# Reordering of the start-up phase: split weight loads, TensorE warm-up matmuls, first-chunk normalisation and denominator work moved between engines

A Trainium2 kernel in raw Bass, reviewed for correctness before it was run.

## The reference

~~~python
import numpy as np
import jax
import jax.numpy as jnp
def _softmax(x, axis=-1):
    return jax.nn.softmax(x, axis=axis)
def _gelu(x):
    return jax.nn.gelu(x, approximate=True)
def _silu(x):
    return jax.nn.silu(x)
def _sigmoid(x):
    return jax.nn.sigmoid(x)
def _layernorm(x, axis=-1, eps=1e-05):
    m = jnp.mean(x, axis=axis, keepdims=True)
    v = jnp.var(x, axis=axis, keepdims=True)
    return (x - m) / jnp.sqrt(v + eps)
def _scatter_add(tgt, idx, src, axis=0):
    return tgt.at[idx].add(src)
def _segment_sum(src, seg, n):
    return jax.ops.segment_sum(src, seg, n)
kernel_name = 'mk_seq_preln_d1_jaxref_r4_f11473'
def setup_inputs(seed: int=0):
    np.random.seed(seed)
    _w = jnp.asarray
    def _L0_attn_setup():
        import jax, jax.numpy as jnp
        import numpy as np
        D = 256
        H = 16
        HKV = 4
        HD = D // H
        L = 64
        EPS = 1e-06
        LN_EPS = 1e-05
        B, S = (2, 256)
        def _feat(x):
            return jax.nn.elu(x) + 1.0
        key = jax.random.key(seed)
        ks = jax.random.split(key, 8)
        w = lambda k, shape: jax.random.normal(k, shape, jnp.float32) * 0.02
        return {'x': jax.random.normal(ks[0], (B, S, D), jnp.float32), 'Wq': w(ks[1], (D, D)), 'bq': jnp.zeros((D,), jnp.float32), 'Wk': w(ks[2], (D, HKV * HD)), 'bk': jnp.zeros((HKV * HD,), jnp.float32), 'Wv': w(ks[3], (D, HKV * HD)), 'bv': jnp.zeros((HKV * HD,), jnp.float32), 'Wc': w(ks[4], (HKV * HD, L)), 'We': w(ks[5], (L, HKV * HD)), 'Wo': w(ks[6], (D, D)), 'bo': jnp.zeros((D,), jnp.float32), 'gamma': jnp.ones((D,), jnp.float32), 'beta': jnp.zeros((D,), jnp.float32)}
    _L0_attn_in = _L0_attn_setup()
    def _L0_ffn_setup():
        import jax, jax.numpy as jnp
        import numpy as np
        DIM = 256
        def _reference_tuple_inner(x, W_r, W_k, W_v, mu_r, mu_k):
            B, T, C = x.shape
            x_prev = jnp.concatenate([jnp.zeros((B, 1, C), x.dtype), x[:, :-1, :]], axis=1)
            xr = mu_r * x + (1.0 - mu_r) * x_prev
            xk = mu_k * x + (1.0 - mu_k) * x_prev
            r = jax.nn.sigmoid(jnp.einsum('btc,dc->btd', xr, W_r))
            k = jnp.einsum('btc,dc->btd', xk, W_k)
            k_act = jnp.square(jax.nn.relu(k))
            out = r * jnp.einsum('btc,dc->btd', k_act, W_v)
            new_state = x[:, -1, :]
            return (out, new_state)
        key = jax.random.key(seed)
        ks = jax.random.split(key, 6)
        B, T, C = (8, 512, DIM)
        x = jax.random.normal(ks[0], (B, T, C), dtype=jnp.float32)
        s = 1.0 / np.sqrt(C)
        W_r = jax.random.uniform(ks[1], (C, C), jnp.float32, -s, s)
        W_k = jax.random.uniform(ks[2], (C, C), jnp.float32, -s, s)
        W_v = jax.random.uniform(ks[3], (C, C), jnp.float32, -s, s)
        mu_r = jax.random.uniform(ks[4], (C,), jnp.float32)
        mu_k = jax.random.uniform(ks[5], (C,), jnp.float32)
        return {'x': x, 'W_r': W_r, 'W_k': W_k, 'W_v': W_v, 'mu_r': mu_r, 'mu_k': mu_k}
    _L0_ffn_in = _L0_ffn_setup()
    _d = {'L0_attn_x': _L0_attn_in['x'], 'L0_attn_Wq': _L0_attn_in['Wq'], 'L0_attn_bq': _L0_attn_in['bq'], 'L0_attn_Wk': _L0_attn_in['Wk'], 'L0_attn_bk': _L0_attn_in['bk'], 'L0_attn_Wv': _L0_attn_in['Wv'], 'L0_attn_bv': _L0_attn_in['bv'], 'L0_attn_Wc': _L0_attn_in['Wc'], 'L0_attn_We': _L0_attn_in['We'], 'L0_attn_Wo': _L0_attn_in['Wo'], 'L0_attn_bo': _L0_attn_in['bo'], 'L0_attn_gamma': _L0_attn_in['gamma'], 'L0_attn_beta': _L0_attn_in['beta'], 'L0_ffn_W_r': _L0_ffn_in['W_r'], 'L0_ffn_W_k': _L0_ffn_in['W_k'], 'L0_ffn_W_v': _L0_ffn_in['W_v'], 'L0_ffn_mu_r': _L0_ffn_in['mu_r'], 'L0_ffn_mu_k': _L0_ffn_in['mu_k']}
    _x0 = _d['L0_attn_x']
    _d['L0_attn_x'] = jax.random.normal(jax.random.fold_in(jax.random.key(seed), 1), (4, 1024, 256), dtype=_x0.dtype)
    del _x0
    return _d
def reference(L0_attn_x, L0_attn_Wq, L0_attn_bq, L0_attn_Wk, L0_attn_bk, L0_attn_Wv, L0_attn_bv, L0_attn_Wc, L0_attn_We, L0_attn_Wo, L0_attn_bo, L0_attn_gamma, L0_attn_beta, L0_ffn_W_r, L0_ffn_W_k, L0_ffn_W_v, L0_ffn_mu_r, L0_ffn_mu_k):
    def _L0_attn_ref(x, Wq, bq, Wk, bk, Wv, bv, Wc, We, Wo, bo, gamma, beta):
        import jax, jax.numpy as jnp
        import numpy as np
        D = 256
        H = 16
        HKV = 4
        HD = D // H
        L = 64
        EPS = 1e-06
        LN_EPS = 1e-05
        B, S = (2, 256)
        def _feat(x):
            return jax.nn.elu(x) + 1.0
        b, s, _ = x.shape
        residual = x
        q = x @ Wq + bq
        k = x @ Wk + bk
        v = x @ Wv + bv
        k = k @ Wc @ We
        v = v @ Wc @ We
        q = q.reshape(b, s, H, HD).transpose(0, 2, 1, 3)
        k = k.reshape(b, s, HKV, HD).transpose(0, 2, 1, 3)
        v = v.reshape(b, s, HKV, HD).transpose(0, 2, 1, 3)
        rep = H // HKV
        k = jnp.repeat(k, rep, axis=1)
        v = jnp.repeat(v, rep, axis=1)
        qf = _feat(q)
        kf = _feat(k)
        kv = jnp.einsum('bhsf,bhsd->bhsfd', kf, v)
        kv_cum = jnp.cumsum(kv, axis=2)
        num = jnp.einsum('bhsf,bhsfd->bhsd', qf, kv_cum)
        den = jnp.einsum('bhsf,bhsf->bhs', qf, jnp.cumsum(kf, axis=2))[..., None] + EPS
        o = num / den
        o = o.transpose(0, 2, 1, 3).reshape(b, s, D)
        o = o @ Wo + bo
        y = residual + o
        mu = jnp.mean(y, axis=-1, keepdims=True)
        var = jnp.var(y, axis=-1, keepdims=True)
        return (y - mu) / jnp.sqrt(var + LN_EPS) * gamma + beta
    def _L0_ffn_ref(x, W_r, W_k, W_v, mu_r, mu_k):
        import jax, jax.numpy as jnp
        import numpy as np
        DIM = 256
        def _reference_tuple_inner(x, W_r, W_k, W_v, mu_r, mu_k):
            B, T, C = x.shape
            x_prev = jnp.concatenate([jnp.zeros((B, 1, C), x.dtype), x[:, :-1, :]], axis=1)
            xr = mu_r * x + (1.0 - mu_r) * x_prev
            xk = mu_k * x + (1.0 - mu_k) * x_prev
            r = jax.nn.sigmoid(jnp.einsum('btc,dc->btd', xr, W_r))
            k = jnp.einsum('btc,dc->btd', xk, W_k)
            k_act = jnp.square(jax.nn.relu(k))
            out = r * jnp.einsum('btc,dc->btd', k_act, W_v)
            new_state = x[:, -1, :]
            return (out, new_state)
        return _reference_tuple_inner(x, W_r, W_k, W_v, mu_r, mu_k)[0]
    x = L0_attn_x
    x = x + _L0_attn_ref(_layernorm(x, axis=-1), L0_attn_Wq, L0_attn_bq, L0_attn_Wk, L0_attn_bk, L0_attn_Wv, L0_attn_bv, L0_attn_Wc, L0_attn_We, L0_attn_Wo, L0_attn_bo, L0_attn_gamma, L0_attn_beta)
    x = x + _L0_ffn_ref(_layernorm(x, axis=-1), L0_ffn_W_r, L0_ffn_W_k, L0_ffn_W_v, L0_ffn_mu_r, L0_ffn_mu_k)
    return x
_drawn_inputs = setup_inputs
def setup_inputs(seed=0):
    import zlib
    import numpy as np
    out = dict(_drawn_inputs(seed))
    spreads = {'L0_attn_bq': (0.0, 2.0),
     'L0_attn_bk': (0.0, 2.0),
     'L0_attn_bv': (0.0, 0.8),
     'L0_attn_bo': (0.0, 0.522),
     'L0_attn_gamma': (1.0, 0.2),
     'L0_attn_beta': (0.0, 0.1)}
    factors = {'L0_attn_Wq': 8.0,
     'L0_attn_Wk': 8.0,
     'L0_attn_Wv': 8.0,
     'L0_attn_Wc': 8.0,
     'L0_attn_We': 8.0,
     'L0_attn_Wo': 8.0,
     'L0_ffn_W_r': 6.348,
     'L0_ffn_mu_r': 8.0}
    for name, (base, spread) in spreads.items():
        noise = np.random.default_rng([zlib.crc32(name.encode()), seed]).standard_normal(out[name].shape)
        drawn = base * np.exp(spread * noise) if base else spread * noise
        out[name] = jnp.asarray(drawn.astype(out[name].dtype))
    for name, factor in factors.items():
        out[name] = (out[name] * factor).astype(out[name].dtype)
    return out
~~~

## The kernel before

This version passed the check below.

Parts that the change does not touch are left out, as marked.

~~~python
from contextlib import ExitStack
import numpy as np
import concourse.bass as bass
from concourse import mybir
P = 128
ALU = mybir.AluOpType
ACT = mybir.ActivationFunctionType
F32 = mybir.dt.float32
AX_X = mybir.AxisListType.X
LN_EPS = 1e-5
DEN_EPS = 1e-6
def build(nc, x, wq, bq, wk, bk, wv, bv, wc, we, wo, bo, gamma, beta, w_r, w_k, w_v, mu_r, mu_k, out):
    NB, S, D = x.shape
    NC = S // P
    KD = D // P
    G, HD = 4, 16
    KV = G * HD
    HALF = P // 2
    T = NB * P
    XBUF, SLOTS = 3, 6
    assert D == 256 and NB == 4 and KV == wk.shape[1] and NC >= 4
    def chunk_at(dram, n):
        return dram[:, n * P:(n + 1) * P, :].rearrange("b t d -> t b d")
    with ExitStack() as ctx:
        def sb(name, *shape):
            return ctx.enter_context(nc.sbuf_tensor(name, [P, *shape], F32))
        def pair(name, *shape):
            return [sb(f"{name}{i}", *shape) for i in range(2)]
        def sem(name):
            return ctx.enter_context(nc.semaphore(name))
        def bank(name, *shape):
            return ctx.enter_context(nc.psum_tensor(name, [P, *shape], F32))
        def flat(t):
            names = "abcd"[:len(t.shape) - 1]
            return t[:] if len(names) == 1 else t[:].rearrange(f"p {' '.join(names)} -> p ({' '.join(names)})")
# ... lines 36 to 77 left out
        stats1, mv1, rstd1 = sb("stats1", NB, 6), sb("mv1", NB, 2), sb("rstd1", NB)
        stats2, mv2, rstd2, neg_mean2, nbias2 = sb("stats2", NB, 6), sb("mv2", NB, 2), sb("rstd2", NB), sb("neg_mean2", NB), sb("nbias2", NB)
        zT, dz = sb("zT", KD, NB, P + 1), sb("dz", KD, NB, P)
        xk, xr = sb("xk", KD, NB, P), sb("xr", KD, NB, P)
        k_act, tanh_r, out_tok = sb("k_act", 2, T), sb("tanh_r", 2, 512), sb("out_tok", NB, D)
        ffn_in = [view(xk, 0, KD, D), view(xk, KD * D, KD, D), view(xr, 0, KD, D)]
        wq_in = view(xr, KD * D, KD, D)
        wkvT, bkv_lhs = view(k_act, 0, 2, D), view(k_act, 2 * D, 2, P)
        wk_in, wv_in = view(k_act, 2 * D + 2 * P, KD, KV), view(k_act, 2 * D + 2 * P + KD * KV, KD, KV)
        kv_in, q_in, ffn_w_in, rows_in = sem("kv_weights_in"), sem("q_weights_in"), sem("ffn_weights_in"), sem("rows_in")
        wq_ready, out_stored, x_loaded = sem("wq_ready"), [sem(f"out_stored{i}") for i in range(2)], [sem(f"x_loaded{i}") for i in range(XBUF)]
        pool_link, pool_const, dve_const, bias_lhs = sem("pool_link"), sem("pool_const"), sem("dve_const"), sem("bias_lhs")
        prep_ps, prep_sb, ffn_w_ps, ffn_w_sb = sem("prep_ps"), sem("prep_sb"), sem("ffn_weights_ps"), sem("ffn_weights_ready")
        s_st0, s_rs0, s_nb0, s_a, s_xb, s_ab = (
            sem("stats0_done"), sem("rstd0_done"), sem("nbias0_ready"), sem("a_ready"), sem("xbeta_ready"), sem("abo_ready"))
        s_aT_ps, s_aT, s_q_ps, s_nq, s_eq, s_qf = (
            sem("aT_ps"), sem("aT_ready"), sem("q_ps"), sem("negq"), sem("expq"), sem("qf_ready"))
        s_kv_ps, s_kv, s_ek, s_ekm, s_kf, s_vh, s_vp = (
            sem("kv_ps"), sem("kv_ready"), sem("expk"), sem("expk_min"), sem("kf_ready"), sem("v_half_ready"), sem("v_heads_ready"))
# ... lines 97 to 103 left out
        s_st2, s_rs2, s_nb2, s_z = sem("stats2_done"), sem("rstd2_done"), sem("nbias2_ready"), sem("z_ready")
        s_zT_ps, s_zcar, s_zT, s_dz, s_xk, s_xr = (
            sem("zT_ps"), sem("zshift_ready"), sem("zT_ready"), sem("dz_ready"), sem("xk_ready"), sem("xr_ready"))
        s_last = sem("last_out_ready")
        s_k_ps, s_rl, s_ka, s_r_ps, s_th, s_v_ps, s_gt, s_out = (
            sem("k_ps"), sem("relu_ready"), sem("kact_ready"), sem("r_ps"), sem("tanh_ready"), sem("v_ps"),
            sem("gated_ready"), sem("out_ready"))
        LAST = NC - 1
        block = ctx.enter_context(nc.Block())
        kv_loads = [(wk_in[:], wk.rearrange("(k p) n -> p k n", p=P)), (wv_in[:], wv.rearrange("(k p) n -> p k n", p=P)),
                    (wc_in[0:64, :], wc), (we_in[0:64, :], we),
                    (bkv_col[0:64, 0:1], bk.rearrange("(n o) -> n o", o=1)),
                    (bkv_col[0:64, 1:2], bv.rearrange("(n o) -> n o", o=1))]
        q_loads = [(wq_in[:], wq.rearrange("(k p) n -> p k n", p=P))]
        q_loads += [(bq_col[32 * g:32 * g + 32, :], bq[64 * g:64 * g + 64].rearrange("(a m) -> m a", a=2)) for g in range(G)]
        ffn_loads = [(dst[:], w.rearrange("(k p) n -> p k n", p=P))
                     for w, dst in ((w_r, ffn_in[0]), (w_k, ffn_in[1]), (w_v, ffn_in[2]))]
        row_loads = [(dst[:], v.partition_broadcast(P)) for v, dst in ((bo, bo_bc), (beta, beta_bc), (gamma, gamma_bc))]
        row_loads += [(wo_sb[32 * g:32 * g + 32, :, :], wo[64 * g:64 * g + 64, :].rearrange("(a m) n -> m a n", a=2))
                      for g in range(G)]
        row_loads += [(dst[:], v.rearrange("(k p) -> p k", p=P)) for v, dst in ((mu_r, mu_r_col), (mu_k, mu_k_col))]
        KV_IN, Q_IN, FFN_IN, ROWS_IN = (16 * len(part) for part in (kv_loads, q_loads, ffn_loads, row_loads))
        x_value = lambda n: 16 * (n // XBUF) + 16
        @block.sync
        def _(sp):
            def load(n):
                if n >= XBUF:
                    sp.wait_ge(s_xb, n - XBUF + 1)
                    sp.wait_ge(s_a, 4 * (n - XBUF) + 4)
                sp.dma_start(x_in[n % XBUF][:], chunk_at(x, n)).then_inc(x_loaded[n % XBUF], 16)
            def store(m):
                for i in range(2):
                    if m < LAST:
                        sp.wait_ge(s_out, 2 * m + i + 1)
                    else:
                        sp.wait_ge(s_last, i + 1)
                    sp.dma_start(chunk_at(out, m)[:, 2 * i:2 * i + 2, :],
                                 out_tok[:, 2 * i:2 * i + 2, :]).then_inc(out_stored[i], 16)
            load(0)
            with nc.allow_non_contiguous_dma(reason="bias and mixing vectors, one element a partition"):
                for dst, src in kv_loads:
                    sp.dma_start(dst, src).then_inc(kv_in, 16)
                load(1)
                for dst, src in ffn_loads:
                    sp.dma_start(dst, src).then_inc(ffn_w_in, 16)
                for dst, src in row_loads:
                    sp.dma_start(dst, src).then_inc(rows_in, 16)
                load(2)
            for n in range(XBUF, NC):
                load(n)
                if n >= 5:
                    store(n - 5)
            for m in range(NC - 5, NC):
                store(m)
            for i in range(2):
                sp.wait_ge(out_stored[i], 16 * NC)
        @block.gpsimd
        def _(pool):
            PL = nc.gpsimd
            links = [0]
            def link(ins):
                links[0] += 1
                ins.then_inc(pool_link, 1)
                pool.wait_ge(pool_link, links[0])
            def rstd(dst, mv, done, value):
                PL.tensor_tensor(dst[:], mv[:, :, 1], ln_eps[:], ALU.add).then_inc(done, 1)
                pool.wait_ge(done, value)
                PL.tensor_tensor(dst[:], dst[:], neg_half[:], ALU.pow).then_inc(done, 1)
            def scale_and_bias(n, mv, neg_mean, dst, nbias, stats_done, done, bias_done):
                pool.wait_ge(stats_done, 8 * n + 8)
                PL.tensor_tensor(neg_mean[:], mv[:, :, 0], neg_one[:], ALU.mult).then_inc(bias_done, 1)
                rstd(dst, mv, done, 2 * n + 1)
                pool.wait_ge(done, 2 * n + 2)
                pool.wait_ge(bias_done, 2 * n + 1)
                PL.tensor_tensor(nbias[:], neg_mean[:], dst[:], ALU.mult).then_inc(bias_done, 1)
            def norm_x(n):
                if n >= 1:
                    pool.wait_ge(s_a, 4 * n)
                scale_and_bias(n, mv0, neg_mean0, rstd0, nbias0, s_st0, s_rs0, s_nb0)
            def first_norm(m):
                pool.wait_ge(s_st1, 8 * m + 8)
                if m >= 1:
                    pool.wait_ge(s_x2, 4 * m)
                rstd(rstd1, mv1, s_rs1, 2 * m + 1)
            def second_norm(m):
                if m >= 1:
                    pool.wait_ge(s_z, 4 * m)
                scale_and_bias(m, mv2, neg_mean2, rstd2, nbias2, s_st2, s_rs2, s_nb2)
            def add_bo(n):
                pool.wait_ge(s_a, 4 * n + 4)
                if n >= 2:
                    pool.wait_ge(s_y, 2 * n - 2)
                PL.tensor_tensor(abo_tok[n % 2][:], a_tok[n % 2][:], bo_bc[:].unsqueeze(1).to_broadcast([P, NB, D]),
                                 ALU.add).then_inc(s_ab, 1)
            def add_beta(n):
                if n >= 2:
                    pool.wait_ge(s_x2, 4 * n - 4)
                pool.wait_ge(x_loaded[n % XBUF], x_value(n))
                PL.tensor_tensor(xb_tok[n % 2][:], x_in[n % XBUF][:], beta_bc[:].unsqueeze(1).to_broadcast([P, NB, D]),
                                 ALU.add).then_inc(s_xb, 1)
            def denominator_terms(n):
                pool.wait_ge(s_ks, 4 * n + 4)
                pool.wait_ge(s_qf, 2 * n + 2)
                if n >= 1:
                    pool.wait_ge(s_den_ps, n)
                PL.tensor_tensor(prod[:], qf[n % 2][:], flat(ksum[n % 2]).unsqueeze(1).to_broadcast([P, 2, T]),
                                 ALU.mult).then_inc(s_prod, 1)
            def token_difference(m):
                for k in range(KD):
                    pool.wait_ge(s_zT, 2 * m + k + 1)
                    if m >= 1:
                        pool.wait_ge(s_xr, 2 * m - 1 + k)
                    PL.tensor_tensor(dz[:, k], zT[:, k, :, 1:P + 1], zT[:, k, :, 0:P], ALU.subtract).then_inc(s_dz, 1)
            def finish(m):
                for i in range(2):
                    pool.wait_ge(s_gt, 2 * m + i + 1)
                    if m >= 1:
                        pool.wait_ge(out_stored[i], 16 * m)
                    PL.tensor_tensor(out_tok[:, 2 * i:2 * i + 2, :], tanh_r[:, i].rearrange("p (b d) -> p b d", b=2),
                                     x2_tok[m % 3][:, 2 * i:2 * i + 2, :], ALU.add).then_inc(s_out, 1)
            def step(c):
                n, m, f = c + 1, c - 1, c - 2
                if f >= 0:
                    token_difference(f)
                if n + 1 < NC:
                    norm_x(n + 1)
                if c == 0:
                    pool.wait_ge(rows_in, ROWS_IN)
                    add_bo(0)
                    add_beta(0)
                if m >= 0:
                    first_norm(m)
                add_bo(n)
                add_beta(n)
                if m >= 0:
                    second_norm(m)
                denominator_terms(n)
                if f >= 0:
                    finish(f)
            def finale(c):
                m, f = c - 1, c - 2
                token_difference(f)
                first_norm(m)
                second_norm(m)
                first_norm(c)
                token_difference(m)
# ... lines 250 to 263 left out
            PL.memset(neg_half[:], -0.5).then_inc(pool_const, 1)
            pool.wait_ge(pool_const, 1)
            norm_x(0)
            link(PL.memset(causal[:], 1.0))
# ... lines 268 to 274 left out
                last = PL.affine_select(out=rows, in_=rows, compare_op=ALU.not_equal, fill=1.0, base=0,
                                        pattern=[[-8, 2], [-1, 8], [0, HD]], channel_multiplier=1)
                if b < NB - 1:
                    link(last)
            last.then_inc(pool_const, 1)
            pool.wait_ge(pool_const, 2)
            PL.memset(zT[:], 0.0).then_inc(pool_const, 1)
            pool.wait_ge(pool_const, 3)
            norm_x(1)
            denominator_terms(0)
            for c in range(LAST):
                step(c)
            finale(LAST)
        @block.tensor
        def _(pe):
            mm, tr = nc.tensor.matmul, nc.tensor.transpose
            def transpose_a(n, k, free):
                pe.wait_ge(s_a, 4 * n + 4)
                if free is not None:
                    pe.wait_ge(*free)
                bk_ = (x2, x0)[k]
                for b in range(NB):
                    last = tr(bk_[:, b * P:(b + 1) * P], a_tok[n % 2][:, b, k * P:(k + 1) * P], ident[:])
                last.then_inc(s_aT_ps, 1)
            def keys_values(n):
                pe.wait_ge(s_aT, 2 * n + 2)
# ... lines 301 to 304 left out
                last.then_inc(s_kv_ps, 1)
            def queries(n, a, bk_):
                for k in range(KD):
                    last = mm(bk_[:, :], wq_sb[:, k, a, :], aT[:, k, :], start=(k == 0), stop=(k == KD - 1))
                last.then_inc(s_q_ps, 1)
            def keys_transposed(n):
                pe.wait_ge(s_kf, 2 * n + 2)
                for b in range(NB):
                    last = tr(x2[:, b * P:(b + 1) * P], kf[:, b, :, :, :], ident[:])
                last.then_inc(s_kT_ps, 1)
            def state_increments(n):
                pe.wait_ge(s_vh, n + 1)
                pe.wait_ge(s_qf, 2 * n + 1 if n else 2)
                for b in range(NB):
                    for g in range(G):
                        last = mm(x0[32 * g:32 * g + 32, 32 * b:32 * b + 32], kf[:, b, g, :, :],
                                  v_half[:, b, :, HD * g:HD * g + HD], start=True, stop=True, skip_group_check=True)
                last.then_inc(s_dS_ps, 1)
            def denominators(n):
                pe.wait_ge(s_prod, n + 1)
                for b in range(NB):
                    mm(x0[32 * b:32 * b + 32, 0:P], eps_cols[:], ones[:], start=True, stop=False, skip_group_check=True)
                for a in range(2):
                    for b in range(NB):
                        last = mm(x0[32 * b:32 * b + 32, 0:P], head_cols[:, a, :], prod[:, a, b * P:(b + 1) * P],
                                  start=False, stop=(a == 1), skip_group_check=True)
                last.then_inc(s_den_ps, 1)
            def spread_reciprocals(n, banks):
                pe.wait_ge(s_rden, n + 1)
# ... lines 334 to 338 left out
                last.then_inc(s_rb_ps, 1)
            def scores(c, b):
                if b == 0:
                    pe.wait_ge(s_kT, 2 * c + 2)
                    pe.wait_ge(s_qf, 2 * c + 2)
                    if c:
                        pe.wait_ge(s_pr, 8 * c)
# ... lines 346 to 413 left out
            def step(c):
# ... lines 415 to 480 left out
                if f >= 0:
                    pe.wait_ge(s_kT, 2 * n + 2)
                    mix_v(f, 1, x2)
                scores(n, 0)
            def finale(c):
                m, f = c - 1, c - 2
                pe.wait_ge(s_rden, c + 1)
# ... lines 488 to 537 left out
                mix_k(c, 1, z1)
                pe.wait_ge(s_th, 2 * m + 1)
                mix_r(c, 0, z2)
                pe.wait_ge(s_th, 2 * m + 2)
                mix_r(c, 1, z3)
                pe.wait_ge(s_gt, 2 * m + 1)
                mix_v(c, 0, x1)
                pe.wait_ge(s_gt, 2 * m + 2)
                mix_v(c, 1, ps_y)
            pe.wait_ge(pool_link, 2)
            for _ in range(14):
                mm(z3[:, 0:P], ident[:], ident[:], start=True, stop=True)
            pe.wait_ge(pool_const, 1)
            pe.wait_ge(kv_in, KV_IN)
            tr(z0[0:64, 0:64], wc_in[0:64, :], ident[0:64, 0:64])
            for i, w in enumerate((wk_in, wv_in)):
                for k in range(KD):
                    last = tr(z1[0:64, i * D + k * P:i * D + (k + 1) * P], w[:, k, :], ident[:])
            last.then_inc(prep_ps, 1)
            pe.wait_ge(prep_sb, 1)
            mm(z0[0:64, 128:128 + KV], wcT[0:64, :], we_in[0:64, :], start=True, stop=True).then_inc(prep_ps, 1)
            transpose_a(0, 0, None)
            transpose_a(0, 1, None)
            pe.wait_ge(prep_sb, 2)
            pe.wait_ge(bias_lhs, 1)
            for i in range(2):
                for k in range(KD):
                    mm(ps_y[:, (k * 2 + i) * KV:(k * 2 + i + 1) * KV], wkvT[0:64, i, k * P:(k + 1) * P],
                       cewe[0:64, :], start=True, stop=True)
            for i in range(2):
                last = mm(ps_y[:, 256 + i * KV:256 + (i + 1) * KV], bkv_lhs[0:64, i, :], cewe[0:64, :],
                          start=True, stop=True)
            last.then_inc(prep_ps, 1)
            pe.wait_ge(prep_sb, 3)
            keys_values(0)
            pe.wait_ge(wq_ready, 1)
            queries(0, 0, x1)
            pe.wait_ge(s_kv, 2)
            queries(0, 1, x0)
            keys_transposed(0)
            state_increments(0)
            pe.wait_ge(pool_const, 2)
            pe.wait_ge(s_tail, 1)
            denominators(0)
            scores(0, 0)
            pe.wait_ge(rows_in, ROWS_IN)
            for c in range(LAST):
                step(c)
            finale(LAST)
        @block.scalar
        def _(act):
            AC = nc.scalar
            def copy(dst, src, **kw):
                return AC.activation(dst, src, ACT.Copy, **kw)
            def a_out(n):
                if n >= 1:
                    act.wait_ge(s_q_ps, 2 * n)
                for k, bk_ in ((0, x2), (1, x0)):
                    act.wait_ge(s_aT_ps, 2 * n + k + 1)
                    copy(aT[:, k, :], bk_[:, :]).then_inc(s_aT, 1)
            def keys(n):
                act.wait_ge(s_kv, 2 * n + 1)
                if n >= 1:
                    act.wait_ge(s_kf, 2 * n)
                AC.activation(ek[:], kb[:], ACT.Exp).then_inc(s_ek, 1)
                act.wait_ge(s_kv, 2 * n + 2)
                copy(v_half[0:HALF, :, 0, :], v_half[0:HALF, :, 1, :]).then_inc(s_vh, 1)
            def queries(n, a, bk_):
                act.wait_ge(s_q_ps, 2 * n + a + 1)
                if n >= 1:
                    act.wait_ge(s_qf, 2 * n - 1 + a)
                AC.activation(eq[:, a, :], bk_[:, :], ACT.Relu, bias=neg_bq[:, a:a + 1], scale=-1.0).then_inc(s_nq, 1)
                act.wait_ge(s_nq, 2 * n + a + 1)
                AC.activation(eq[:, a, :], eq[:, a, :], ACT.Exp, scale=-1.0).then_inc(s_eq, 1)
            def values(n):
                act.wait_ge(s_kv, 2 * n + 2)
# ... lines 614 to 620 left out
            def state_blocks(n):
                act.wait_ge(s_tail, n + 1)
                for u in range(2):
                    for j in range(2):
                        copy(state[:, (2 * n + 1 + u) % SLOTS, :, j, :], tail[n % 2][:, :, u, :],
                             scale=row_mask[:, j:j + 1]).then_inc(s_state, 1)
            def keys_transposed(n):
                act.wait_ge(s_ks, 4 * n + 4)
                if n >= 2:
                    act.wait_ge(s_sc, 8 * n - 8)
                for j in range(2):
                    copy(kfT[n % 2][:, :, j, :], x2[:, :].rearrange("p (r s) -> p r s", s=HALF),
                         scale=row_mask[:, j:j + 1]).then_inc(s_kT, 1)
            def reciprocals(n):
                act.wait_ge(s_rb_ps, n + 1)
                if n >= 2:
                    act.wait_ge(s_oT, 4 * n - 4)
                copy(rden_bc[n % 2][:].rearrange("p b a t -> p b (a t)"), ps_z[:, :, 0:2 * P]).then_inc(s_rb, 1)
            def normalise_x(n):
                act.wait_ge(x_loaded[n % XBUF], x_value(n))
                act.wait_ge(s_nb0, 2 * n + 2)
                if n >= 2:
                    act.wait_ge(s_aT_ps, 2 * n - 2)
                    act.wait_ge(s_ab, n - 1)
                for b in range(NB):
# ... lines 646 to 669 left out
            def gate_r(m, i, bk_):
                act.wait_ge(s_r_ps, 2 * m + i + 1)
                if m >= 1:
                    act.wait_ge(s_out, 2 * m - 1 + i)
                AC.activation(tanh_r[:, i, :], bk_[:, :], ACT.Tanh, scale=0.5).then_inc(s_th, 1)
            def step(c):
                n, m, f = c + 1, c - 1, c - 2
                if f >= 0:
# ... lines 678 to 680 left out
                if c == 0:
                    act.wait_ge(ffn_w_ps, 1)
                    copy(flat(wrT), x1[:, :]).then_inc(ffn_w_sb, 1)
                if n + 1 < NC:
                    normalise_x(n + 1)
# ... lines 686 to 693 left out
                if c == 0:
                    act.wait_ge(ffn_w_ps, 2)
                    copy(flat(wkT), x1[:, :]).then_inc(ffn_w_sb, 1)
                if f >= 0:
                    channel_k(f, 0, x1)
                    channel_k(f, 1, x0)
                if c == 0:
                    act.wait_ge(ffn_w_ps, 3)
                    copy(flat(wvT), x1[:, :], scale=0.5).then_inc(ffn_w_sb, 1)
                keys_transposed(n)
                if m >= 0:
                    normalise_z(m)
            def finale(c):
                m, f = c - 1, c - 2
                act.wait_ge(s_rb_ps, c + 1)
                act.wait_ge(s_oT, 4 * c - 4)
                for b, bk_ in ((0, ps_y), (1, x2), (2, x0), (3, x1)):
                    copy(rden_bc[c % 2][:, b].rearrange("p a t -> p (a t)"), bk_[:, 0:2 * P]).then_inc(s_rb, 1)
                shift_z(f, x0, x1)
                channel_k(f, 0, z0)
# ... lines 714 to 720 left out
                gate_r(m, 0, z2)
                normalise_z(c)
                gate_r(m, 1, z3)
                shift_z(c, x0, x2)
                channel_k(c, 0, z0)
                channel_k(c, 1, z1)
                gate_r(c, 0, z2)
                gate_r(c, 1, z3)
            with nc.allow_non_contiguous_dma(reason="bias and mixing vectors, one element a partition"):
                for dst, src in q_loads:
                    act.dma_start(dst, src).then_inc(q_in, 16)
            act.wait_ge(q_in, Q_IN)
            for k in range(KD):
                last = copy(wq_sb[:, k, :, :].rearrange("p a (g m) -> p a g m", g=G),
                            wq_in[:, k, :].rearrange("p (g a m) -> p a g m", g=G, a=2))
            last.then_inc(wq_ready, 1)
            act.wait_ge(prep_ps, 1)
            copy(wcT[0:64, :], z0[0:64, 0:64])
            copy(wkvT[0:64, :, :].rearrange("p i n -> p (i n)"), z1[0:64, :]).then_inc(prep_sb, 1)
            act.wait_ge(prep_ps, 2)
            copy(cewe[0:64, :], z0[0:64, 128:128 + KV]).then_inc(prep_sb, 1)
            a_out(0)
            act.wait_ge(prep_ps, 3)
            copy(flat(wkv_sb), ps_y[:, 0:256])
            copy(bkv_bc[:], ps_y[:, 256:384]).then_inc(prep_sb, 1)
            act.wait_ge(dve_const, 1)
            keys(0)
            queries(0, 0, x1)
            queries(0, 1, x0)
            normalise_x(1)
            keys_transposed(0)
            values(0)
            state_blocks(0)
            act.wait_ge(pool_const, 3)
            for c in range(LAST):
                step(c)
            finale(LAST)
        @block.vector
        def _(dve):
            V = nc.vector
            def row_stats(src, stats, done, value, rows):
                for b in rows:
                    V.bn_stats(stats[:, b, :], src[:, b, :]).then_inc(done, 1)
            def row_means(stats, mv, done, value):
                dve.wait_ge(done, value + NB)
# ... lines 766 to 783 left out
            def key_features(n):
                dve.wait_ge(s_ek, n + 1)
                V.tensor_scalar(ek[:], ek[:], 1.0, None, ALU.min).then_inc(s_ekm, 1)
                dve.wait_ge(s_ekm, n + 1)
                for j in range(2):
                    V.scalar_tensor_tensor(out=kf[:, :, :, j, :], in0=kb[:].rearrange("p b (g d) -> p b g d", d=HD),
                                           scalar=1.0, in1=ek[:].rearrange("p b (g d) -> p b g d", d=HD),
                                           op0=ALU.add, op1=ALU.max).then_inc(s_kf, 1)
            def queries(n, a, bk_):
                dve.wait_ge(s_eq, 2 * n + a + 1)
                V.scalar_tensor_tensor(out=qf[n % 2][:, a, :], in0=bk_[:, :], scalar=bq_1[:, a:a + 1],
                                       in1=eq[:, a, :], op0=ALU.add, op1=ALU.max).then_inc(s_qf, 1)
            def key_sums(n):
                dve.wait_ge(s_kT_ps, n + 1)
                if n >= 2:
                    dve.wait_ge(s_prod, n - 1)
                for b in range(NB):
                    before = ksum[(n - 1) % 2][:, b, P - 1:P] if n else 0.0
                    V.tensor_tensor_scan(ksum[n % 2][:, b, :], ones[:], x2[:, b * P:(b + 1) * P], before,
                                         ALU.mult, ALU.add).then_inc(s_ks, 1)
            def states(n):
                dve.wait_ge(s_dS_ps, n + 1)
                V.tensor_tensor(tail[n % 2][:], x0[:, 0:NB * 2 * HD].rearrange("p (b u d) -> p b u d", b=NB, u=2),
                                tail[(n - 1) % 2][:, :, 1:2, :].to_broadcast([P, NB, 2, HD]), ALU.add).then_inc(s_tail, 1)
            def reciprocal(n):
                dve.wait_ge(s_den_ps, n + 1)
                if n >= 1:
                    dve.wait_ge(s_rb_ps, n)
                V.reciprocal(rden[:], x0[:, 0:P]).then_inc(s_rden, 1)
            def mask(c, b):
                if c or b >= 2:
                    dve.wait_ge(s_o, 4 * c + b - 1)
                for h in range(2):
                    dve.wait_ge(s_sc, 8 * c + 2 * b + h + 1)
                    V.tensor_tensor(probs[b % 2][:, 2 * h:2 * h + 2, :].rearrange("p g (r s) -> p g r s", s=HALF),
                                    ps_z[:, 2 * h:2 * h + 2, 0:2 * P].rearrange("p g (r s) -> p g r s", s=HALF),
                                    causal[:].unsqueeze(1).unsqueeze(1).to_broadcast([P, 2, 4, HALF]),
                                    ALU.mult).then_inc(s_pr, 1)
            def divide(c, b):
                dve.wait_ge(s_o, 4 * c + b + 1)
# ... lines 824 to 830 left out
                V.tensor_tensor(oT[c % 2][:, :, b, :].rearrange("p a (u s) -> p a u s", u=2),
                                ps_y[:, off:off + 2 * P].rearrange("p (u a s) -> p a u s", u=2, a=2),
                                rden_bc[c % 2][:, b, :, :].rearrange("p a (u s) -> p a u s", u=2), ALU.mult).then_inc(s_oT, 1)
            def add_residual(m, i, bk_):
                if i == 0:
# ... lines 836 to 846 left out
            def centre(m):
                dve.wait_ge(s_st1, 8 * m + 8)
                for b in range(NB):
                    V.scalar_tensor_tensor(out=y_tok[:, b, :], in0=y_tok[:, b, :], scalar=mv1[:, b, 0:1], in1=gamma_bc[:],
                                           op0=ALU.subtract, op1=ALU.mult).then_inc(s_t, 1)
            def second_residual(m):
                dve.wait_ge(s_rs1, 2 * m + 2)
# ... lines 854 to 857 left out
                for b in range(NB):
                    dve.wait_ge(s_t, 4 * m + b + 1)
                    V.scalar_tensor_tensor(out=x2_tok[m % 3][:, b, :], in0=y_tok[:, b, :], scalar=rstd1[:, b:b + 1],
                                           in1=xb_tok[m % 2][:, b, :], op0=ALU.mult, op1=ALU.add).then_inc(s_x2, 1)
            def second_stats(m):
                if m >= 1:
                    dve.wait_ge(s_nb2, 2 * m)
                dve.wait_ge(s_x2, 4 * m + 4)
                row_stats(x2_tok[m % 3], stats2, s_st2, 8 * m, range(NB))
                row_means(stats2, mv2, s_st2, 8 * m)
            def token_shift(m, k, dst, mu, done, read):
                if m >= 1:
                    dve.wait_ge(read, 2 * m)
                dve.wait_ge(s_dz, 2 * m + k + 1)
                V.scalar_tensor_tensor(out=dst[:, k], in0=dz[:, k], scalar=mu[:, k:k + 1],
                                       in1=zT[:, k, :, 0:P], op0=ALU.mult, op1=ALU.add).then_inc(done, 1)
            def token_difference(m):
                for k in range(KD):
                    dve.wait_ge(s_zT, 2 * m + k + 1)
                    V.tensor_tensor(dz[:, k], zT[:, k, :, 1:P + 1], zT[:, k, :, 0:P], ALU.subtract).then_inc(s_dz, 1)
            for_k, for_r = (xk, mu_k_col, s_xk, s_k_ps), (xr, mu_r_col, s_xr, s_r_ps)
            def gate(m, i, bk_):
                dve.wait_ge(s_th, 2 * m + i + 1)
                dve.wait_ge(s_v_ps, 2 * m + i + 1)
                V.scalar_tensor_tensor(out=tanh_r[:, i, :], in0=tanh_r[:, i, :], scalar=1.0, in1=bk_[:, :],
                                       op0=ALU.add, op1=ALU.mult).then_inc(s_gt, 1)
            def step(c):
                n, m, f = c + 1, c - 1, c - 2
                mask(c, 0)
                if n + 1 < NC:
                    norm_x(n + 1)
                if f >= 0:
                    token_shift(f, 0, *for_r)
                    token_shift(f, 1, *for_r)
                if m >= 0:
                    add_residual(m, 0, x1)
                    add_residual(m, 1, x2)
                mask(c, 1)
                keys_values(n)
# ... lines 897 to 901 left out
                divide(c, 0)
                mask(c, 2)
                queries(n, 0, x0)
                if f >= 0:
                    token_shift(f, 0, *for_k)
                    token_shift(f, 1, *for_k)
                queries(n, 1, x1)
                divide(c, 1)
                states(n)
                if m >= 0:
                    second_stats(m)
                key_sums(n)
                mask(c, 3)
                divide(c, 2)
                if f >= 0:
                    gate(f, 0, x1)
                reciprocal(n)
                divide(c, 3)
                if f >= 0:
                    gate(f, 1, x2)
            def finale(c):
                m, f = c - 1, c - 2
                mask(c, 0)
# ... lines 925 to 970 left out
            for j in range(2):
                V.tensor_reduce(row_mask[:, j:j + 1], head_cols[:, 0, j:8:2], AX_X, ALU.add)
            dve.wait_ge(q_in, Q_IN)
            V.tensor_scalar(neg_bq[:], bq_col[:], -1.0, None, ALU.mult)
            V.tensor_scalar(bq_1[:], bq_col[:], 1.0, None, ALU.add).then_inc(dve_const, 1)
            def norm_x_scale(n):
                dve.wait_ge(s_st0, 8 * n + 8)
                dve.wait_ge(s_rs0, 2 * n + 2)
                for b in range(NB):
                    V.tensor_scalar(a_tok[n % 2][:, b, :], x_in[n][:, b, :], mv0[:, b, 0:1], rstd0[:, b:b + 1], ALU.subtract,
                                    ALU.mult).then_inc(s_a, 1)
            norm_x_scale(0)
            dve.wait_ge(kv_in, KV_IN)
            dve.wait_ge(dve_const, 2)
            for i in range(2):
                last = V.tensor_scalar(bkv_lhs[0:64, i, :], ones[0:64, :], bkv_col[0:64, i:i + 1], None, ALU.mult)
            last.then_inc(bias_lhs, 1)
            norm_x(1)
            dve.wait_ge(prep_sb, 3)
            keys_values(0)
            key_features(0)
            queries(0, 0, x1)
            queries(0, 1, x0)
            key_sums(0)
            states(0)
            reciprocal(0)
            dve.wait_ge(rows_in, ROWS_IN)
            for c in range(LAST):
                step(c)
            finale(LAST)
_INS = ['L0_attn_x', 'L0_attn_Wq', 'L0_attn_bq', 'L0_attn_Wk', 'L0_attn_bk', 'L0_attn_Wv', 'L0_attn_bv', 'L0_attn_Wc',
        'L0_attn_We', 'L0_attn_Wo', 'L0_attn_bo', 'L0_attn_gamma', 'L0_attn_beta', 'L0_ffn_W_r', 'L0_ffn_W_k',
        'L0_ffn_W_v', 'L0_ffn_mu_r', 'L0_ffn_mu_k']
def kernel(**inputs):
    import numpy as _np
# ... lines 1006 to 1010 left out
    for name in _INS:
        a = _np.ascontiguousarray(inputs[name])
        arrays[f"in_{name}_dram"] = a
        args.append(nc.dram_tensor(f"in_{name}_dram", a.shape, _mybir.dt.from_np(a.dtype), kind="ExternalInput").ap())
    args.append(nc.dram_tensor("out_dram", inputs['L0_attn_x'].shape, _mybir.dt.float32, kind="ExternalOutput").ap())
# ... lines 1016 to 1019 left out
~~~

## The change

The change shortens the time before the steady loop. It loads the compression weights on the scalar queue under their own semaphore and lets each consumer wait only for the loads it needs. It fills TensorE gaps with short `keep_busy` matmuls. The first chunks' work is spread differently: VectorE normalises chunk 1 and forms the first two denominator products, the second query half of chunk 0 goes to `z0`, and `scores(0, 0)` is issued before `denominators(0)`.

~~~diff
--- before.py
+++ after.py
@@ -83,8 +83,9 @@
         ffn_in = [view(xk, 0, KD, D), view(xk, KD * D, KD, D), view(xr, 0, KD, D)]
         wq_in = view(xr, KD * D, KD, D)
         wkvT, bkv_lhs = view(k_act, 0, 2, D), view(k_act, 2 * D, 2, P)
         wk_in, wv_in = view(k_act, 2 * D + 2 * P, KD, KV), view(k_act, 2 * D + 2 * P + KD * KV, KD, KV)
+        c_in, bias_in = sem("compression_weights_in"), sem("kv_biases_in")
         kv_in, q_in, ffn_w_in, rows_in = sem("kv_weights_in"), sem("q_weights_in"), sem("ffn_weights_in"), sem("rows_in")
         wq_ready, out_stored, x_loaded = sem("wq_ready"), [sem(f"out_stored{i}") for i in range(2)], [sem(f"x_loaded{i}") for i in range(XBUF)]
         pool_link, pool_const, dve_const, bias_lhs = sem("pool_link"), sem("pool_const"), sem("dve_const"), sem("bias_lhs")
         prep_ps, prep_sb, ffn_w_ps, ffn_w_sb = sem("prep_ps"), sem("prep_sb"), sem("ffn_weights_ps"), sem("ffn_weights_ready")
@@ -109,21 +110,22 @@
             sem("k_ps"), sem("relu_ready"), sem("kact_ready"), sem("r_ps"), sem("tanh_ready"), sem("v_ps"),
             sem("gated_ready"), sem("out_ready"))
         LAST = NC - 1
         block = ctx.enter_context(nc.Block())
-        kv_loads = [(wk_in[:], wk.rearrange("(k p) n -> p k n", p=P)), (wv_in[:], wv.rearrange("(k p) n -> p k n", p=P)),
-                    (wc_in[0:64, :], wc), (we_in[0:64, :], we),
-                    (bkv_col[0:64, 0:1], bk.rearrange("(n o) -> n o", o=1)),
-                    (bkv_col[0:64, 1:2], bv.rearrange("(n o) -> n o", o=1))]
+        kv_loads = [(wk_in[:], wk.rearrange("(k p) n -> p k n", p=P)), (wv_in[:], wv.rearrange("(k p) n -> p k n", p=P))]
+        c_loads = [(wc_in[0:64, :], wc), (we_in[0:64, :], we)]
+        bias_loads = [(bkv_col[0:64, 0:1], bk.rearrange("(n o) -> n o", o=1)),
+                      (bkv_col[0:64, 1:2], bv.rearrange("(n o) -> n o", o=1))]
         q_loads = [(wq_in[:], wq.rearrange("(k p) n -> p k n", p=P))]
         q_loads += [(bq_col[32 * g:32 * g + 32, :], bq[64 * g:64 * g + 64].rearrange("(a m) -> m a", a=2)) for g in range(G)]
         ffn_loads = [(dst[:], w.rearrange("(k p) n -> p k n", p=P))
                      for w, dst in ((w_r, ffn_in[0]), (w_k, ffn_in[1]), (w_v, ffn_in[2]))]
         row_loads = [(dst[:], v.partition_broadcast(P)) for v, dst in ((bo, bo_bc), (beta, beta_bc), (gamma, gamma_bc))]
         row_loads += [(wo_sb[32 * g:32 * g + 32, :, :], wo[64 * g:64 * g + 64, :].rearrange("(a m) n -> m a n", a=2))
                       for g in range(G)]
         row_loads += [(dst[:], v.rearrange("(k p) -> p k", p=P)) for v, dst in ((mu_r, mu_r_col), (mu_k, mu_k_col))]
-        KV_IN, Q_IN, FFN_IN, ROWS_IN = (16 * len(part) for part in (kv_loads, q_loads, ffn_loads, row_loads))
+        KV_IN, C_IN, BIAS_IN, Q_IN, FFN_IN, ROWS_IN = (
+            16 * len(part) for part in (kv_loads, c_loads, bias_loads, q_loads, ffn_loads, row_loads))
         x_value = lambda n: 16 * (n // XBUF) + 16
         @block.sync
         def _(sp):
             def load(n):
@@ -142,8 +144,10 @@
             load(0)
             with nc.allow_non_contiguous_dma(reason="bias and mixing vectors, one element a partition"):
                 for dst, src in kv_loads:
                     sp.dma_start(dst, src).then_inc(kv_in, 16)
+                for dst, src in bias_loads:
+                    sp.dma_start(dst, src).then_inc(bias_in, 16)
                 load(1)
                 for dst, src in ffn_loads:
                     sp.dma_start(dst, src).then_inc(ffn_w_in, 16)
                 for dst, src in row_loads:
@@ -226,19 +230,20 @@
                 if f >= 0:
                     token_difference(f)
                 if n + 1 < NC:
                     norm_x(n + 1)
-                if c == 0:
-                    pool.wait_ge(rows_in, ROWS_IN)
-                    add_bo(0)
-                    add_beta(0)
                 if m >= 0:
                     first_norm(m)
+                if c == 0:
+                    pool.wait_ge(s_kf, 2 * n + 2)
                 add_bo(n)
                 add_beta(n)
-                if m >= 0:
+                if f >= 0:
                     second_norm(m)
-                denominator_terms(n)
+                    denominator_terms(n)
+                elif m >= 0:
+                    denominator_terms(n)
+                    second_norm(m)
                 if f >= 0:
                     finish(f)
             def finale(c):
                 m, f = c - 1, c - 2
@@ -280,9 +285,12 @@
             pool.wait_ge(pool_const, 2)
             PL.memset(zT[:], 0.0).then_inc(pool_const, 1)
             pool.wait_ge(pool_const, 3)
             norm_x(1)
-            denominator_terms(0)
+            pool.wait_ge(rows_in, ROWS_IN)
+            pool.wait_ge(s_prod, 1)
+            add_bo(0)
+            add_beta(0)
             for c in range(LAST):
                 step(c)
             finale(LAST)
         @block.tensor
@@ -313,9 +321,10 @@
                     last = tr(x2[:, b * P:(b + 1) * P], kf[:, b, :, :, :], ident[:])
                 last.then_inc(s_kT_ps, 1)
             def state_increments(n):
                 pe.wait_ge(s_vh, n + 1)
-                pe.wait_ge(s_qf, 2 * n + 1 if n else 2)
+                if n:
+                    pe.wait_ge(s_qf, 2 * n + 1)
                 for b in range(NB):
                     for g in range(G):
                         last = mm(x0[32 * g:32 * g + 32, 32 * b:32 * b + 32], kf[:, b, g, :, :],
                                   v_half[:, b, :, HD * g:HD * g + HD], start=True, stop=True, skip_group_check=True)
@@ -543,44 +552,59 @@
                 pe.wait_ge(s_gt, 2 * m + 1)
                 mix_v(c, 0, x1)
                 pe.wait_ge(s_gt, 2 * m + 2)
                 mix_v(c, 1, ps_y)
+            def keep_busy(count):
+                for _ in range(count):
+                    mm(z3[:, 0:P], ident[:], ident[:], start=True, stop=True)
             pe.wait_ge(pool_link, 2)
-            for _ in range(14):
-                mm(z3[:, 0:P], ident[:], ident[:], start=True, stop=True)
+            keep_busy(9)
             pe.wait_ge(pool_const, 1)
+            pe.wait_ge(c_in, C_IN)
+            tr(z0[0:64, 0:64], wc_in[0:64, :], ident[0:64, 0:64])
             pe.wait_ge(kv_in, KV_IN)
-            tr(z0[0:64, 0:64], wc_in[0:64, :], ident[0:64, 0:64])
             for i, w in enumerate((wk_in, wv_in)):
                 for k in range(KD):
                     last = tr(z1[0:64, i * D + k * P:i * D + (k + 1) * P], w[:, k, :], ident[:])
             last.then_inc(prep_ps, 1)
+            keep_busy(2)
             pe.wait_ge(prep_sb, 1)
             mm(z0[0:64, 128:128 + KV], wcT[0:64, :], we_in[0:64, :], start=True, stop=True).then_inc(prep_ps, 1)
-            transpose_a(0, 0, None)
-            transpose_a(0, 1, None)
+            keep_busy(2)
             pe.wait_ge(prep_sb, 2)
-            pe.wait_ge(bias_lhs, 1)
             for i in range(2):
                 for k in range(KD):
                     mm(ps_y[:, (k * 2 + i) * KV:(k * 2 + i + 1) * KV], wkvT[0:64, i, k * P:(k + 1) * P],
                        cewe[0:64, :], start=True, stop=True)
+            pe.wait_ge(bias_lhs, 1)
             for i in range(2):
                 last = mm(ps_y[:, 256 + i * KV:256 + (i + 1) * KV], bkv_lhs[0:64, i, :], cewe[0:64, :],
                           start=True, stop=True)
             last.then_inc(prep_ps, 1)
+            for b in range(NB):
+                pe.wait_ge(s_a, b + 1)
+                for k, bk_ in ((0, x2), (1, x0)):
+                    last = tr(bk_[:, b * P:(b + 1) * P], a_tok[0][:, b, k * P:(k + 1) * P], ident[:])
+                    if b == NB - 1:
+                        last.then_inc(s_aT_ps, 1)
+            keep_busy(3)
             pe.wait_ge(prep_sb, 3)
             keys_values(0)
             pe.wait_ge(wq_ready, 1)
             queries(0, 0, x1)
+            keys_transposed(0)
+            queries(0, 1, z0)
             pe.wait_ge(s_kv, 2)
-            queries(0, 1, x0)
-            keys_transposed(0)
             state_increments(0)
+            keep_busy(6)
+            scores(0, 0)
             pe.wait_ge(pool_const, 2)
             pe.wait_ge(s_tail, 1)
             denominators(0)
-            scores(0, 0)
+            pe.wait_ge(rows_in, ROWS_IN)
+            for c in range(LAST):
+                step(c)
+            finale(LAST)
             pe.wait_ge(rows_in, ROWS_IN)
             for c in range(LAST):
                 step(c)
             finale(LAST)
@@ -726,8 +750,10 @@
                 channel_k(c, 1, z1)
                 gate_r(c, 0, z2)
                 gate_r(c, 1, z3)
             with nc.allow_non_contiguous_dma(reason="bias and mixing vectors, one element a partition"):
+                for dst, src in c_loads:
+                    act.dma_start(dst, src).then_inc(c_in, 16)
                 for dst, src in q_loads:
                     act.dma_start(dst, src).then_inc(q_in, 16)
             act.wait_ge(q_in, Q_IN)
             for k in range(KD):
@@ -745,11 +771,13 @@
             copy(bkv_bc[:], ps_y[:, 256:384]).then_inc(prep_sb, 1)
             act.wait_ge(dve_const, 1)
             keys(0)
             queries(0, 0, x1)
-            queries(0, 1, x0)
-            normalise_x(1)
-            keys_transposed(0)
+            act.wait_ge(s_kT_ps, 1)
+            for j in range(2):
+                copy(kfT[0][:, :, j, :], x2[:, :].rearrange("p (r s) -> p r s", s=HALF),
+                     scale=row_mask[:, j:j + 1]).then_inc(s_kT, 1)
+            queries(0, 1, z0)
             values(0)
             state_blocks(0)
             act.wait_ge(pool_const, 3)
             for c in range(LAST):
@@ -809,8 +837,15 @@
                 dve.wait_ge(s_den_ps, n + 1)
                 if n >= 1:
                     dve.wait_ge(s_rb_ps, n)
                 V.reciprocal(rden[:], x0[:, 0:P]).then_inc(s_rden, 1)
+            def denominator_terms(n):
+                dve.wait_ge(s_ks, 4 * n + 4)
+                dve.wait_ge(s_qf, 2 * n + 2)
+                if n >= 1:
+                    dve.wait_ge(s_den_ps, n)
+                V.tensor_tensor(prod[:], qf[n % 2][:], flat(ksum[n % 2]).unsqueeze(1).to_broadcast([P, 2, T]),
+                                ALU.mult).then_inc(s_prod, 1)
             def mask(c, b):
                 if c or b >= 2:
                     dve.wait_ge(s_o, 4 * c + b - 1)
                 for h in range(2):
@@ -883,8 +918,10 @@
                                        op0=ALU.add, op1=ALU.mult).then_inc(s_gt, 1)
             def step(c):
                 n, m, f = c + 1, c - 1, c - 2
                 mask(c, 0)
+                if c == 0:
+                    reciprocal(0)
                 if n + 1 < NC:
                     norm_x(n + 1)
                 if f >= 0:
                     token_shift(f, 0, *for_r)
@@ -907,11 +944,17 @@
                     token_shift(f, 1, *for_k)
                 queries(n, 1, x1)
                 divide(c, 1)
                 states(n)
-                if m >= 0:
+                if f >= 0:
                     second_stats(m)
-                key_sums(n)
+                    key_sums(n)
+                else:
+                    key_sums(n)
+                    if m < 0:
+                        denominator_terms(n)
+                    else:
+                        second_stats(m)
                 mask(c, 3)
                 divide(c, 2)
                 if f >= 0:
                     gate(f, 0, x1)
@@ -979,22 +1022,24 @@
                 for b in range(NB):
                     V.tensor_scalar(a_tok[n % 2][:, b, :], x_in[n][:, b, :], mv0[:, b, 0:1], rstd0[:, b:b + 1], ALU.subtract,
                                     ALU.mult).then_inc(s_a, 1)
             norm_x_scale(0)
-            dve.wait_ge(kv_in, KV_IN)
+            dve.wait_ge(bias_in, BIAS_IN)
             dve.wait_ge(dve_const, 2)
             for i in range(2):
                 last = V.tensor_scalar(bkv_lhs[0:64, i, :], ones[0:64, :], bkv_col[0:64, i:i + 1], None, ALU.mult)
             last.then_inc(bias_lhs, 1)
             norm_x(1)
             dve.wait_ge(prep_sb, 3)
             keys_values(0)
             key_features(0)
+            norm_x_scale(1)
             queries(0, 0, x1)
-            queries(0, 1, x0)
+            dve.wait_ge(s_kT, 2)
             key_sums(0)
+            queries(0, 1, z0)
             states(0)
-            reciprocal(0)
+            denominator_terms(0)
             dve.wait_ge(rows_in, ROWS_IN)
             for c in range(LAST):
                 step(c)
             finale(LAST)
~~~

## The check

The check is the build for the chip, then a run in the instruction-level simulator with its race detector on. The run must end, and the outputs must be finite and agree with the reference within bounds. The ways it can end:

A. it passes
B. a data race: two accesses to the same memory (SBUF, PSUM or DRAM) that nothing orders, a PSUM bank conflict among them
C. a semaphore race: a wait that different increments can meet, or an increment or clear that is not ordered with a wait and can change what the wait sees
D. deadlock or hang: instructions wait on each other for ever, whether the build finds the cycle, the simulator stops, or the run times out
E. NaN or inf turns up in an output or on the way
F. wrong values: finite, but they differ from the reference by more than the check allows
G. a read of memory that was never written or still holds another tile's data, or an access out of bounds
H. the build refuses the kernel: no space, an operand or instruction that the hardware rules do not allow, or a check of the builder such as low-precision accumulation
I. the chip stops the program with an error

## The review, before the run

**Least trusted: the end of the tensor block.** The hunk removes `scores(0, 0)` after `denominators(0)` and adds `pe.wait_ge(rows_in, ROWS_IN)`, `for c in range(LAST): step(c)` and `finale(LAST)`. The same four lines stay below as context. TensorE therefore runs the whole loop and finale twice. SP, Pool, ACT and DVE run theirs once.

Nothing stops the second pass. Every wait is `wait_ge`, and the second pass asks for the same values as the first. Its waits are already met, so it neither hangs nor synchronises.

The first pass ends with `mix_v(c, 0, x1)`, then `pe.wait_ge(s_gt, 2 * m + 2)` and `mix_v(c, 1, ps_y)`, with m = LAST-1. The last two gates raise `s_gt` to 2·LAST+1 and 2·LAST+2. The largest `s_gt` value visible in the tensor block is 2·LAST, and the forward pass needs no later one.

DVE must still read those two result banks after `s_v_ps`, through `in1=bk_[:, :]` in `gate`. TensorE meanwhile starts `step(0)` again. That step produces the FFN weight transposes that ACT copies from `x1`, and the attention outputs that `divide` reads from `ps_y`. Neither write is ordered after DVE's last gate reads.

ACT's `gate_r(c, 0, z2)` and `gate_r(c, 1, z3)` look exposed too. The visible finale waits on `s_th` only up to 2·m+2, while a repeated `scores` writes the score banks. The z names appear to be banks of `ps_z`.

This is a write-after-read race on PSUM. By the Trainium skill's PSUM page, hardware does not arbitrate two engines on one bank and quadrant, so it is a bank conflict as well.

**Semaphores in the second pass.** TensorE alone raises `s_v_ps`, `s_sc` and `s_o`, in program order. Extra increments come after the ones the consumers need, so a data race is likelier than a semaphore race.

**Rest of the change, first pass:**
- Loads: TensorE waits `c_in` = 32 before `wc_in` and `we_in`, and `kv_in` = 32 before wk and wv. DVE waits `bias_in` = 32 before `bkv_col`. Safe.
- Chunk 0 transposes: each `b` waits `s_a >= b + 1`, and `s_aT_ps` rises once per bank at b = 3. `a_out(0)` comes after `prep_sb` = 2 and before 3. No cycle.
- `queries(0, 1, z0)`: ACT's earlier read of `z0` is covered by `prep_sb` = 2. `scores(0, 0)` may overwrite `z0` only after `s_qf >= 2`, which follows both the ACT and the DVE reads.
- `x2`: ACT copies it to `kfT` after `s_kT_ps >= 1`. DVE waits `s_kT >= 2` before `key_sums(0)`, so the two do not read the bank together.
- `x0`: `state_increments(0)` follows `s_kv >= 2`. It no longer needs the `s_qf` wait, since queries left that bank. `denominators(0)` waits `s_tail`.
- `s_a`: DVE gives 4 and 8, and ACT continues from chunk 2 behind `s_nb0 >= 6`. Pool's `norm_x(2)` waits `s_a >= 8`. Ordered.
- `s_prod`: DVE raises it for n = 0 and 1, Pool from n = 2 behind `s_den_ps >= 2`. One increment per chunk, no `prod` overlap.
- Pool's new `s_prod >= 1` and `s_kf >= 4` waits depend on DVE's prologue and its step 0. Neither needs the delayed `add_bo(1)` or `add_beta(1)`. No cycle found.
- `keep_busy` writes only `z3[:, 0:P]`, before any consumer of that bank.
- The moved `reciprocal(0)` still waits `s_den_ps`, and `mask(0, 0)` needs only `scores(0, 0)`, which is issued earlier.
- Shapes and numerics: the moved products and normalisation use the same formulas. No new layout, dtype or unwritten read was found.

The first-pass reordering holds up. The duplicated tensor program does not, and its first unordered accesses are to PSUM still being read.

Chances: A 2%, B 86%, C 4%, D 3%, E 1%, F 2%, G 1%, H 1%, I 0%.

Forecast: B.

## The result

The version failed with a data race.

~~~text
PsumBankConflict: PSUM bank conflict (core 0): PE WRITE(ps_z) and the earlier Activation READ(ps_z) both use PSUM bank 2, partitions 0-31, and nothing orders them: the earlier instruction is Activation instruction #299 and engine PE is only synchronized with Activation instructions through #298. Two engines may not access one 2048-byte PSUM bank within the same 32-partition quadrant at the same time, reads included and whether or not their bytes overlap (here partitions 0-127 on Activation and 0-127 on PE): the bank is one single-ported RAM per partition and the hardware does not arbitrate. On trn2 the NEFF runs to completion and NRT reports TRAINIUM_NC_ERROR_TYPE_PSUM_COLLISION (NRT_EXEC_COMPLETED_WITH_ERR, code 1004), a colliding read can return corrupted data and a colliding Activation or DVE write is mostly dropped; measured for every pairing of a PE write, an Activation read or write and a DVE read or write in one block, clean across quadrants and across banks. Order the two with a semaphore wait, or put them on different banks. (neuron-cc's scheduler fences such pairs, in a pass concourse does not run; Tile serializes the accesses to each PSUM bank.)
Prior Instruction I-5061 : ACT Activation wait:S[out_ready]>=13 out=[dt.float32@tanh_r_set:[[1024, 128], [1, 512]]] in=[dt.float32@ps_z_set+1024:[[2048, 128], [1, 512]], 0, 0.5, 0] func=ActivationFunctionType.Tanh  update:S[tanh_ready]++1
Current Instruction I-2553 :  PE Matmult out=[dt.float32@ps_z_set+1024:[[2048, 128], [1, 128]]] in=[dt.float32@rden_set+8192:[[128, 32], [1, 128]], dt.float32@head_rows_set+16384:[[256, 32], [1, 128]]] start_tensor_calc=True stop_tensor_calc=True tile_size=(32, 128) tile_position=(64, 0) 
~~~

## The repair

A later version passed the same check. Against the failing version:

~~~diff
--- before.py
+++ after.py
@@ -598,22 +598,18 @@
             keep_busy(6)
             scores(0, 0)
             pe.wait_ge(pool_const, 2)
             pe.wait_ge(s_tail, 1)
             denominators(0)
             pe.wait_ge(rows_in, ROWS_IN)
             for c in range(LAST):
                 step(c)
             finale(LAST)
-            pe.wait_ge(rows_in, ROWS_IN)
-            for c in range(LAST):
-                step(c)
-            finale(LAST)
         @block.scalar
         def _(act):
             AC = nc.scalar
             def copy(dst, src, **kw):
                 return AC.activation(dst, src, ACT.Copy, **kw)
             def a_out(n):
                 if n >= 1:
                     act.wait_ge(s_q_ps, 2 * n)
                 for k, bk_ in ((0, x2), (1, x0)):
~~~

## Why

**The fault.** In the tensor block the change adds these lines after `denominators(0)`, in place of `scores(0, 0)`:

`pe.wait_ge(rows_in, ROWS_IN)`
`for c in range(LAST):`
`step(c)`
`finale(LAST)`

The same four lines were already there as context and remain below. TensorE therefore runs the loop and the finale twice, while the scalar, vector, Pool and SP programs run theirs once.

**Nothing holds the second pass back at this point.** The first pass has already met the `rows_in` wait. The steps use `wait_ge` against targets computed from the chunk index, and the second pass asks for the same targets again. Such waits pass at once and order nothing new.

**Decoding the message.** With S = 1024, NC is 8 and LAST is 7.

- The prior instruction is a Tanh that waits `S[out_ready]>=13` and writes the first half of `tanh_r`. In `gate_r` the wait is `2 * m - 1 + i`, so i = 0 gives m = 7. It reads `ps_z_set+1024`, which is bank 2 at 512 floats a bank. This is the finale's `gate_r(c, 0, z2)`.
- The current instruction multiplies `rden` with `head_rows` into the same bank. Its `rden` offset 8192, over 128 a row, is partition 64, which is batch 2. These operands belong to `spread_reciprocals`.
- In the finale the spread results lie elsewhere, since ACT copies them from `ps_y`, `x2`, `x0` and `x1`. In a step they lie in `ps_z`, where ACT's `reciprocals` reads `ps_z[:, :, 0:2 * P]`. The write therefore comes from a step.
- That step cannot belong to the first pass. The Tanh waits `s_r_ps` for the finale's `mix_r(c, 0, z2)`, and that wait places every earlier TensorE instruction before the Tanh. Only a step after the finale can be unordered with it.

**Why exactly #299.** The finale's last visible waits on `s_th` stop at 2·m + 2 = 14 with m = 6. The Tanh raises `s_th` to 15, and no later TensorE wait among the printed lines asks for that. In ACT's code the calls before it are `channel_k(c, 0, z0)` and `channel_k(c, 1, z1)`. The tool's "only synchronized with Activation instructions through #298" fits TensorE having waited for those before the last `mix_v`, though the body of `mix_v` is left out. It would also explain why any earlier second-pass writes to `z0` and `z1` raised nothing and bank 2 was the first complaint.

**The repair.** It deletes the second copy of the four lines and changes nothing else. The offending write no longer exists, so this is a cure and not a silencing. The printed diff shows the load split, `keep_busy`, the moved `denominator_terms` and `reciprocal`, and the `z0` query bank all unchanged, and that version passed. None of them caused the failure.

**Not settled.** The message does not give the trip of the second-pass step. The run stopped at this pair, so it does not show whether DVE's last `gate` reads of `x1` and `ps_y`, or the surplus increments, would also have been reported. What the output would have held is likewise not run.

## On a chip

Yes, it could do harm: if the stray write meets the Tanh's read in time, the skill's PSUM page says the hardware does not arbitrate, the run ends with status 1004 and the read mostly gets wrong data. If the write lands first, the Tanh reads spread reciprocals instead of the gate's input in the columns written, as the code and the message show. Whether the two overlap on a chip was not run.

## The review in hindsight

The review was right in both cause and letter. The deciding step was reading the diff together with its context: it saw that the same four lines "stay below as context", so TensorE runs the loop and finale twice against one pass on every other engine. It then noted that repeated `wait_ge` targets are already met, which ruled out a hang.

It also found the missing guard, that the finale "waits on `s_th` only up to 2·m+2".

One detail differed from the report, though the run does not show it wrong. It ranked DVE's reads of `x1` and `ps_y` first and named "a repeated `scores`" as the writer of the score banks. The reported pair was ACT's `gate_r(c, 0, z2)` against `spread_reciprocals`. ACT's `reciprocals`, which reads `ps_z[:, :, 0:2 * P]`, showed that this helper also writes those banks in a step.

## What to carry to other kernels

When a hunk adds lines at the end of an engine's program, read it joined to the context below and count how often each engine runs each loop. Where nothing lowers the semaphores, a second pass over `wait_ge` targets already reached is not held back by them; it can run unordered against engines still finishing the first. For the last reader of each PSUM bank on each engine, check that the next writer on another engine waits, directly or through other waits, for that read to finish.
